# A change to a kernel

A Trainium2 kernel in raw Bass. Each change is traced through the code before it is run; then its result is given, and at the end why.

## The inputs

From the reference program:

~~~python
kernel_name = 'mk_flamingo_gated_d1_seqx_r2_bcf1f4'
~~~

The reference program's inputs, by name, type and shape:

~~~text
x: float32 [2, 1024, 2048]
ctx_4096: float32 [2, 2048, 2048]
g_xattn: float32 [1]
g_ffn: float32 [1]
L0_xattn_x1_scale: float32 [1]
L0_xattn_x1_zp: float32 [1]
L0_xattn_x2_scale: float32 [1]
L0_xattn_x2_zp: float32 [1]
L0_ffn_base_W: float32 [2048, 2048]
L0_ffn_router_W: float32 [8, 2048]
L0_ffn_lora_A: float32 [8, 2048, 16]
L0_ffn_lora_B: float32 [8, 16, 2048]
~~~

## The kernel

This version passes the check below. Parts that the changes do not touch are left out, as marked.

~~~python
import concourse.bass as bass
from concourse import mybir
from contextlib import ExitStack
F32 = mybir.dt.float32
F32R = mybir.dt.float32r
BF16 = mybir.dt.bfloat16
F16 = mybir.dt.float16
U8 = mybir.dt.uint8
ALU = mybir.AluOpType
ACT = mybir.ActivationFunctionType
AX = mybir.AxisListType
P = 128
D = 2048
TOK = 2048
K = D // P
NW = 512
NB = D // NW
GT = 512
G = TOK // GT
M = GT // P
TILES = G * M
ITS = G * NB
E, R = 8, 16
ER = E * R
AR = ER + E
TOP_K = 2
SCALING = 2.0
EPS = 1e-5
MID = 128.0
PK = 4
CP = K // PK
CTX_STEP = {0: 1, 1: 2, 2: 3, 5: 4, 6: 5, 7: 6, 8: 7}
WK = 2
WP = K // WK
WG = NB * WP
RING = 4
LEAD = 2 * RING
CHAIN_B = 50
KIB = 1024
class Chain:
    def __init__(self, eng, sem, base=0):
        self.eng, self.sem, self.base, self.n = eng, sem, base, 0
    def __call__(self, ins):
        self.n += 1
        ins.then_inc(self.sem, 1)
        self.eng.wait_ge(self.sem, self.base + self.n)
def build(nc, x, ctx, wt, ar, lb, scal, x1s, out):
    es = ExitStack()
    with es:
        top = nc.sbuf_base
        def at(name, off, shape, dt):
            return nc.alloc_sbuf_tensor_at(name, shape, dt, offset=off)
        def psum(name, shape, dt):
            return es.enter_context(nc.psum_tensor(name, shape, dt))
        def sem(name):
            return es.enter_context(nc.semaphore(name))
# ... lines 57 to 60 left out
        CTX = AT1 + 16 * KIB
        CST = CTX + 64 * KIB
        SMALL = CST + 20 * KIB
        LAST = SMALL + 21 * KIB
        xg = [at("x_group_even", XG0, [P, M, D], F32), at("x_group_odd", XG1, [P, M, D], F32)]
        aT = [at("aT_even", AT0, [P, K, GT], BF16), at("aT_odd", AT1, [P, K, GT], BF16)]
        ctxq = at("ctx_quant", CTX, [P, NB, K, NW], BF16)
        cst = [at(f"ctx_stage{s}", CST + 8 * KIB * s, [P, PK, NW], F32) for s in range(2)]
        cu8 = [at(f"ctx_u8_{s}", CST + 16 * KIB + 2 * KIB * s, [P, PK, NW], U8) for s in range(2)]
        anat = at("a_rows", SMALL, [P, D], BF16)
        xu8 = at("x_u8", SMALL + 4 * KIB, [P, D], U8)
        csum = at("ctx_part_sums", SMALL + 6 * KIB, [P, NB, NW], F16)
        half = at("ctx_half_sums", SMALL + 10 * KIB, [P, 2, NW], F16)
        quart = at("ctx_quarter_sums", SMALL + 12 * KIB, [P, NW], F16)
        colb = [at(f"col_term{s}", SMALL + 13 * KIB + 2 * KIB * s, [P, NW], F32) for s in range(2)]
        yev = [at(f"y_evac{s}", SMALL + 17 * KIB + 2 * KIB * s, [P, NW], F32) for s in range(2)]
# ... lines 77 to 79 left out
        hh = at("hT_hi", CTX, [P, K, GT], F32R)
        hl = at("hT_lo", CTX + 32 * KIB, [P, K, GT], F32R)
        arh = at("ar_hi", CST, [P, K, AR], F32R)
        arl = at("ar_lo", CST + 9 * KIB, [P, K, AR], F32R)
        bh = at("b_hi", AT1, [P, D], F32R)
        bl = at("b_lo", AT1 + 8 * KIB, [P, D], F32R)
        res = [at(f"residual{m}", SMALL + 2 * KIB * m, [P, NW], F32) for m in range(M)]
        mids = at("mid_scaled", SMALL + 8 * KIB, [P, M, E, R], F32)
        mth = at("midT_hi", SMALL + 10 * KIB, [P, GT], F32R)
        mtl = at("midT_lo", SMALL + 12 * KIB, [P, GT], F32R)
        mid = at("mid", SMALL + 14 * KIB, [P, M, AR], F32)
# ... lines 91 to 93 left out
        def keep(name, shape, dt, size):
            off, o[0] = o[0], o[0] + (size + 31) // 32 * 32
            return at(name, off, shape, dt)
        idf = keep("identity_f32", [P, P], F32, 512)
        idb = keep("identity_bf16", [P, P], BF16, 256)
        ones = keep("ones_f16", [P, P], F16, 256)
# ... lines 100 to 105 left out
        mv = keep("mean_var", [P, M, 2], F32, 32)
# ... lines 107 to 110 left out
        qs = keep("quant_scale_bias", [P, 4], F32, 16)
        asum = keep("a_row_sum", [P, 1], F32, 4)
        crow = keep("row_terms", [P, TILES], F32, 64)
# ... lines 114 to 120 left out
        s1, z1, s2, z2 = (sc[:, i:i + 1] for i in range(4))
        inv1, inv2, cg, d1, d2, cd1, cd2, ckd = (cst_[:, i:i + 1] for i in range(8))
        gate2 = th[:, 1:2]
        acc = [psum(f"acc{m}", [P, NW], F32) for m in range(M)]
        tpa = psum("aT_psum", [P, K, P], BF16)
        tpb = [tpa[:, 8 * s:8 * s + 8, :].rearrange("p a b -> p (a b)").bitcast(F32) for s in range(2)]
        colp = psum("col_psum", [P, NW], F32)
        s_const = sem("s_const")
# ... lines 129 to 135 left out
        qs_ready = sem("qs_ready")
        xu8_ready = sem("xu8_ready")
# ... lines 138 to 140 left out
        c_in = [sem(f"c_in{s}") for s in range(2)]
        cu8_ready = sem("cu8_ready")
        c_conv = sem("c_conv")
        block_ready = sem("block_ready")
        col_ready = sem("col_ready")
        colb_ready = sem("colb_ready")
        pool_add = sem("pool_add")
        pe_unit = sem("pe_unit")
        evac_done = sem("evac_done")
        x1_ready = sem("x1_ready")
        x1_stored = [sem(f"x1_stored{a}") for a in range(2)]
        s_chain_b = sem("s_chain_b")
# ... lines 153 to 164 left out
        ar_evac = sem("ar_evac")
# ... lines 166 to 173 left out
        out_ready = sem("out_ready")
        out_stored = [sem(f"out_stored{m}") for m in range(M)]
        def rows(t, g, m, n):
            return t[bass.ds(g * GT + m * P, P), n * NW:(n + 1) * NW]
        def w_piece(X):
            Y = X % WG
            k0, n = WK * (Y % WP), Y // WP
            return wt[k0 * P:(k0 + WK) * P, n * NW:(n + 1) * NW].rearrange("(k p) n -> p k n", p=P)
        def lead_piece(i):
            return 4 * AR if i < RING else NW
        block = es.enter_context(nc.Block())
        @block.sync
        def _(sp):
            def load_x(t):
                g, m = t // M, t % M
                if g >= 2:
                    sp.wait_ge(x1_stored[g % 2], 16 * NB * (g // 2))
                sp.dma_start(xg[g % 2][:, m, :], x[t * P:(t + 1) * P, :]).then_inc(x_in[g % 2][m], 16)
            def load_ctx(q):
                c, p = q // CP, q % CP
                b, n = c // NB, c % NB
                if q >= 2:
                    sp.wait_ge(cu8_ready, q - 1)
                src = ctx[b, p * PK * P:(p + 1) * PK * P, n * NW:(n + 1) * NW]
                sp.dma_start(cst[q % 2][:, :, :], src.rearrange("(k p) n -> p k n", p=P))\
                    .then_inc(c_in[q % 2], 16)
            def load_group(g):
                for m in range(M):
                    sp.dma_start(xg[0][:, m, :], x1s[bass.ds(g * GT + m * P, P), :])\
                        .then_inc(g_in[m], 16)
            def load_lead(i, slot):
                w = lead_piece(i)
                if i < RING:
                    src = ar[4 * i * P:4 * (i + 1) * P, :].rearrange("(k p) n -> p k n", p=P)
                    dst = wst[slot][:, 0:w].rearrange("p (k n) -> p k n", n=AR)
                else:
                    src, dst = lb[:, (i - RING) * NW:(i - RING + 1) * NW], wst[slot][:, 0:w]
                sp.dma_start(dst, src).then_inc(w_in[slot], 16)
            def load_w(X):
                sp.dma_start(wst[X % RING][:, :].rearrange("p (k n) -> p k n", n=NW), w_piece(X))\
                    .then_inc(w_in[X % RING], 16)
            def load_res(g, n):
                for m in range(M):
                    sp.dma_start(res[m][:, :], rows(x1s, g, m, n)).then_inc(r_in[m], 16)
            sp.dma_start(sc[:, :], scal).then_inc(s_const, 16)
            load_x(0)
            for p in range(CP):
                load_ctx(p)
                if p + 1 < M:
                    load_x(p + 1)
            load_x(M)
            for i in range(ITS):
                c = CTX_STEP.get(i)
                if c is not None:
                    for p in range(CP):
                        load_ctx(CP * c + p)
                if M + 1 + i < TILES:
                    load_x(M + 1 + i)
                if i == ITS - NB:
                    sp.wait_ge(x1_stored[0], 16 * NB * 2)
                    load_group(0)
                    sp.wait_ge(pe_unit, M * NB * (G - 1))
                    for r in range(RING):
                        load_lead(r, r)
# ... lines 238 to 246 left out
            def group(g, last):
                for j in range(NB):
                    for q in range(WP):
                        X = WP * j + RING + q
# ... lines 251 to 269 left out
        def _(pool):
# ... lines 271 to 273 left out
            pool.memset(tri[:, :, :], 1.0).then_inc(s_id, 1)
            pool.wait_ge(s_id, 4)
            for t in (idf, idb):
                pool.affine_select(out=t[:, :], in_=t[:, :], compare_op=ALU.not_equal, fill=1.0, base=0,
# ... lines 278 to 280 left out
            for i in range(ITS):
                g, n = i // NB, i % NB
                pool.wait_ge(colb_ready, i + 1)
                for m in range(M):
                    pool.wait_ge(xu8_ready, M * g + m + 1)
                    blk = xg[g % 2][:, m, n * NW:(n + 1) * NW]
                    pool.tensor_tensor(blk, blk, colb[i % 2][:, :], ALU.add).then_inc(pool_add, 1)
        @block.scalar
        def _(act):
            act.wait_ge(s_const, 16)
            act.activation(th[:, :], sc[:, 4:6], ACT.Tanh).then_inc(s_gate, 1)
            def std(t):
                act.wait_ge(var_ready, t + 1)
                act.activation(sd[:, 0:1], ve[:, 0:1], ACT.Sqrt).then_inc(std_ready, 1)
            def x_to_u8(t):
                act.wait_ge(qs_ready, t + 1)
                if t >= 1:
                    act.wait_ge(a_ready, t)
                act.activation(xu8[:, :], xg[(t // M) % 2][:, t % M, :], ACT.Identity,
                               scale=qs[:, 0:1], bias=qs[:, 1:2]).then_inc(xu8_ready, 1)
            def ctx_to_u8(q):
                act.wait_ge(c_in[q % 2], 16 * (q // 2 + 1))
                if q >= 2:
                    act.wait_ge(c_conv, q - 1)
                act.activation(cu8[q % 2][:, :, :], cst[q % 2][:, :, :], ACT.Identity,
                               scale=inv2, bias=z2).then_inc(cu8_ready, 1)
            def aT_copy(t):
                g, m = t // M, t % M
                act.wait_ge(tp_ready, t + 1)
                if g >= 2:
                    act.wait_ge(pe_unit, M * NB * (g - 1))
                act.activation(aT[g % 2][:, :, m * P:(m + 1) * P], tpa[:, :, :], ACT.Copy)\
                    .then_inc(aT_ready, 1)
            def evac(u):
                i, m = u // M, u % M
                t = M * (i // NB) + m
                act.wait_ge(pe_unit, u + 1)
                act.wait_ge(a_ready, t + 1)
                if u >= 2:
                    act.wait_ge(x1_ready, u - 1)
                act.activation(yev[u % 2][:, :], acc[m][:, :], ACT.Identity, scale=cg,
                               bias=crow[:, t:t + 1]).then_inc(evac_done, 1)
            def store_x1(i):
                g, n = i // NB, i % NB
                act.wait_ge(x1_ready, M * (i + 1))
                dst = x1s[g * GT:(g + 1) * GT, n * NW:(n + 1) * NW].rearrange("(m p) n -> p m n", p=P)
                act.dma_start(dst, xg[g % 2][:, :, n * NW:(n + 1) * NW]).then_inc(x1_stored[g % 2], 16)
            act.wait_ge(s_cst, 1)
            for t in range(M):
                std(t)
                x_to_u8(t)
                ctx_to_u8(t)
                aT_copy(t)
            for i in range(ITS):
                t, c = M + i, CTX_STEP.get(i)
                if i >= 1:
                    store_x1(i - 1)
                for m in range(M):
                    if c is not None:
                        ctx_to_u8(CP * c + m)
# ... lines 341 to 344 left out
                    evac(M * i + m)
                if t < TILES:
                    aT_copy(t)
                if i == ITS - NB:
                    act.wait_ge(var2_ready, 1)
                    act.activation(sd[:, :], ve[:, :], ACT.Sqrt).then_inc(std2_ready, 1)
                    for r in range(RING):
                        act.wait_ge(w_in[r], 16)
                        w = lead_piece(r)
                        act.activation(arh[:, 4 * r:4 * r + 4, :],
# ... lines 355 to 357 left out
            def w_hi(g, X, lead=LEAD):
                s = X % RING
                act.wait_ge(w_in[s], g * (16 * WG // RING) + 16 * ((lead + X) // RING + 1))
                if lead == LEAD:
                    act.wait_ge(w_used, g * WG + (X - RING + 1))
                act.activation(wh[s][:, :], wst[s][:, :], ACT.Copy).then_inc(wh_ready, 1)
            def b_hi(r):
                act.wait_ge(w_in[r], 16 * 3)
                act.activation(bh[:, r * NW:(r + 1) * NW], wst[r][:, 0:NW], ACT.Copy).then_inc(wh_ready, 1)
            def h_hi(g, k):
                act.wait_ge(t_ready, g * K + (k + 1))
                act.activation(hh[:, k, :], tpb[k % 2], ACT.Copy).then_inc(hh_ready, 1)
# ... lines 370 to 379 left out
            def group(g, last):
                act.wait_ge(lg_ready, g + 1)
                act.activation(ex[:, :, :], lg[:, :, :], ACT.Exp).then_inc(ex_ready, 1)
                for j in range(NB):
                    for q in range(WP):
# ... lines 385 to 393 left out
                        X = WP * j + RING + q
# ... lines 395 to 403 left out
        def _(dve):
# ... lines 405 to 413 left out
            link(dve.tensor_scalar(cd2, cg, d2, None, ALU.mult))
            dve.tensor_scalar(ckd, cd1, d2, float(D), ALU.mult, ALU.mult).then_inc(s_cst, 1)
            dve.wait_ge(s_cst, 1)
            def chunk_stats(chain, chunks, src):
                for c in range(D // NW):
                    chain(dve.bn_stats(chunks[:, 6 * c:6 * c + 6], src[:, c * NW:(c + 1) * NW]))
            def rstd(chain, w):
                chain(dve.reciprocal(rs[:, 0:w], sd[:, 0:w]))
                chain(dve.tensor_tensor(nt[:, 0:w], rs[:, 0:w], rs[:, 0:w], ALU.mult))
                chain(dve.tensor_tensor(nt[:, 0:w], nt[:, 0:w], ve[:, 0:w], ALU.mult))
                chain(dve.tensor_scalar(nt[:, 0:w], nt[:, 0:w], -0.5, 1.5, ALU.mult, ALU.add))
                chain(dve.tensor_tensor(rs[:, 0:w], rs[:, 0:w], nt[:, 0:w], ALU.mult))
            def x_stats(t):
                g, m = t // M, t % M
                dve.wait_ge(x_in[g % 2][m], 16 * (g // 2 + 1))
                chunk_stats(link, st[:, :], xg[g % 2][:, m, :])
                link(dve.bn_aggr(mv[:, 0, :], st[:, :]))
                dve.tensor_scalar(ve[:, 0:1], mv[:, 0, 1:2], EPS, None, ALU.add).then_inc(var_ready, 1)
            def x_scale(t):
                dve.wait_ge(std_ready, t + 1)
                rstd(link, 1)
                link(dve.tensor_scalar(qs[:, 0:1], rs[:, 0:1], inv1, None, ALU.mult))
                link(dve.tensor_scalar(qs[:, 2:3], mv[:, 0, 0:1], qs[:, 0:1], -1.0, ALU.mult, ALU.mult))
                dve.tensor_scalar(qs[:, 1:2], qs[:, 2:3], z1, None, ALU.add).then_inc(qs_ready, 1)
            def x_widen(t):
                dve.wait_ge(xu8_ready, t + 1)
                if t >= 1:
                    dve.wait_ge(tp_ready, t)
                link(dve.tensor_scalar(anat[:, :], xu8[:, :], -MID, 0.0, ALU.add, ALU.add,
                                       accum_out=asum[:, :]))
                dve.tensor_scalar(crow[:, t:t + 1], asum[:, :], cd2, ckd, ALU.mult, ALU.add)\
                    .then_inc(a_ready, 1)
            def ctx_widen(q):
                c, p = q // CP, q % CP
                n = c % NB
                dve.wait_ge(cu8_ready, q + 1)
                if c >= NB:
                    dve.wait_ge(pe_unit, M * (c + 1))
                dst = ctxq[:, n, PK * p:PK * (p + 1), :]
                dve.tensor_scalar(dst, cu8[q % 2][:, :, :], -MID, None, ALU.add).then_inc(c_conv, 1)
                dve.wait_ge(c_conv, q + 1)
                link(dve.tensor_tensor(half[:, :, :], dst[:, 0:2, :], dst[:, 2:4, :], ALU.add))
                to = csum[:, n, :] if p == 0 else quart[:, :]
                link(dve.tensor_tensor(to, half[:, 0, :], half[:, 1, :], ALU.add))
                if p:
                    ins = dve.tensor_tensor(csum[:, n, :], csum[:, n, :], quart[:, :], ALU.add)
                    if p == CP - 1:
                        ins.then_inc(block_ready, 1)
                    else:
                        link(ins)
            def col_term(i):
                dve.wait_ge(col_ready, i + 1)
                if i >= 2:
                    dve.wait_ge(pool_add, M * (i - 1))
                dve.tensor_scalar(colb[i % 2][:, :], colp[:, :], cd1, None, ALU.mult)\
                    .then_inc(colb_ready, 1)
            def x1_add(u):
                i, m = u // M, u % M
                g, n = i // NB, i % NB
                dve.wait_ge(evac_done, u + 1)
                dve.wait_ge(pool_add, u + 1)
                blk = xg[g % 2][:, m, n * NW:(n + 1) * NW]
                dve.tensor_tensor(blk, yev[u % 2][:, :], blk, ALU.add).then_inc(x1_ready, 1)
            for t in range(M):
# ... lines 478 to 480 left out
                ctx_widen(t)
            cb = Chain(dve, s_chain_b)
            def group_stats(chain, g, m):
                dve.wait_ge(g_in[m], g * 16 + 16)
                chunk_stats(chain, st2[:, m, :], xg[0][:, m, :])
            def group_mean_var(chain, m):
                chain(dve.bn_aggr(mv[:, m, :], st2[:, m, :]))
            def group_var(chain):
                dve.tensor_scalar(ve[:, :], mv[:, :, 1], EPS, None, ALU.add).then_inc(var2_ready, 1)
            def normalise(chain, m):
                blk = xg[0][:, m, :]
                ins = dve.tensor_scalar(blk, blk, mv[:, m, 0:1], rs[:, m:m + 1], ALU.subtract, ALU.mult)
                if m == M - 1:
                    ins.then_inc(xn_ready, 1)
                else:
                    chain(ins)
            for i in range(ITS):
                t, c = M + i, CTX_STEP.get(i)
                col_term(i)
                for m in range(M):
                    if c is not None:
                        ctx_widen(CP * c + m)
                    if m == 1 and t < TILES:
                        x_scale(t)
                    x1_add(M * i + m)
# ... lines 506 to 509 left out
                    if i == ITS - NB:
# ... lines 511 to 514 left out
                if i == ITS - NB + 1:
# ... lines 516 to 519 left out
                    for r in range(RING):
                        dve.wait_ge(wh_ready, r + 1)
                        w = lead_piece(r)
                        dve.tensor_tensor(arl[:, 4 * r:4 * r + 4, :],
                                          wst[r][:, 0:w].rearrange("p (k n) -> p k n", n=AR),
                                          arh[:, 4 * r:4 * r + 4, :].bitcast(F32), ALU.subtract)\
                            .then_inc(wl_ready, 1)
            def w_lo(g, X, lead=LEAD):
                s = X % RING
                dve.wait_ge(wh_ready, g * WG + (lead + X + 1))
                dve.tensor_tensor(wl[s][:, :], wst[s][:, :], wh[s][:, :].bitcast(F32), ALU.subtract)\
                    .then_inc(wl_ready, 1)
            def b_lo(r):
                dve.wait_ge(wh_ready, LEAD + r + 1)
                cols = slice(r * NW, (r + 1) * NW)
                dve.tensor_tensor(bl[:, cols], wst[r][:, 0:NW], bh[:, cols].bitcast(F32), ALU.subtract)\
                    .then_inc(wl_ready, 1)
            def h_lo(g, k):
                dve.wait_ge(hh_ready, g * K + (k + 1))
                dve.tensor_tensor(hl[:, k, :], tpb[k % 2], hh[:, k, :].bitcast(F32), ALU.subtract)\
                    .then_inc(hl_ready, 1)
# ... lines 541 to 548 left out
            def router(chain, g):
                for m in range(M):
                    dve.wait_ge(ar_done, g * M + (m + 1))
                    dve.tensor_copy(mid[:, m, :], acc[m][:, 0:AR]).then_inc(ar_evac, 1)
                dve.wait_ge(ar_evac, g * M + M)
                L = mid[:, :, ER:AR]
                chain(dve.tensor_reduce(mx[:, :], L, AX.X, ALU.max))
                dve.tensor_tensor(lg[:, :, :], L, mx[:, :].unsqueeze(2).to_broadcast([P, M, E]),
                                  ALU.subtract).then_inc(lg_ready, 1)
                for m in range(M):
                    lj = mid[:, m, ER:AR].unsqueeze(1).to_broadcast([P, E, E])
                    le = mid[:, m, ER:AR].unsqueeze(2).to_broadcast([P, E, E])
                    chain(dve.tensor_tensor(rank[:, m, :, :], lj, le, ALU.is_gt))
                    chain(dve.tensor_tensor(rankeq[:, m, :, :], lj, le, ALU.is_equal))
                    chain(dve.tensor_tensor(rankeq[:, m, :, :], rankeq[:, m, :, :], tri[:, :, :], ALU.mult))
                chain(dve.tensor_tensor(rank[:, :, :, :], rank[:, :, :, :], rankeq[:, :, :, :], ALU.add))
                chain(dve.tensor_reduce(rk[:, :, :], rank[:, :, :, :], AX.X, ALU.add))
                dve.wait_ge(ex_ready, g + 1)
                chain(dve.scalar_tensor_tensor(out=wsel[:, :, :], in0=rk[:, :, :], scalar=float(TOP_K),
                                               in1=ex[:, :, :], op0=ALU.is_lt, op1=ALU.mult))
                chain(dve.tensor_reduce(den[:, :], wsel[:, :, :], AX.X, ALU.add))
                chain(dve.reciprocal(den[:, :], den[:, :]))
                chain(dve.scalar_tensor_tensor(out=wsel[:, :, :], in0=wsel[:, :, :], scalar=SCALING,
                                               in1=den[:, :].unsqueeze(2).to_broadcast([P, M, E]),
                                               op0=ALU.mult, op1=ALU.mult))
                for m in range(M):
                    ins = dve.tensor_tensor(mids[:, m, :, :],
                                            mid[:, m, 0:ER].rearrange("p (e r) -> p e r", r=R),
                                            wsel[:, m, :].unsqueeze(2).to_broadcast([P, E, R]), ALU.mult)
                    if m == M - 1:
                        ins.then_inc(mids_ready, 1)
                    else:
                        chain(ins)
            def group(g, last):
                chain = Chain(dve, s_chain_b, g * CHAIN_B)
                router(chain, g)
                for j in range(NB):
                    for q in range(WP):
# ... lines 587 to 601 left out
                        X = WP * j + RING + q
# ... lines 603 to 608 left out
                    for m in range(M):
                        dve.wait_ge(acc_done, g * ITS + (M * j + m + 1))
                        dve.wait_ge(r_in[m], g * (16 * NB) + 16 * (j + 1))
                        dve.scalar_tensor_tensor(out=res[m][:, :], in0=acc[m][:, :], scalar=gate2,
                                                 in1=res[m][:, :], op0=ALU.mult, op1=ALU.add)\
                            .then_inc(out_ready, 1)
                assert last or chain.n == CHAIN_B, chain.n
            with dve.Fori(0, G - 1) as g:
# ... lines 617 to 619 left out
        def _(pe):
            pe.wait_ge(s_id, 7)
            def transpose_a(t):
                pe.wait_ge(a_ready, t + 1)
                if t >= 1:
                    pe.wait_ge(aT_ready, t)
                for k in range(K):
                    ins = pe.transpose(tpa[:, k, :], anat[:, k * P:(k + 1) * P], idb[:, :])
                ins.then_inc(tp_ready, 1)
            for t in range(M):
                transpose_a(t)
            for i in range(ITS):
                g, n = i // NB, i % NB
                pe.wait_ge(block_ready, NB * (g // 2) + n + 1)
                if i >= 1:
                    pe.wait_ge(colb_ready, i)
                pe.matmul(colp[:, :], ones[:, :], csum[:, n, :], start=True, stop=True).then_inc(col_ready, 1)
                for m in range(M):
                    u = M * i + m
                    pe.wait_ge(aT_ready, M * g + m + 1)
                    if i >= 1:
                        pe.wait_ge(evac_done, u - M + 1)
                    for k in range(K):
                        ins = pe.matmul(acc[m][:, :], aT[g % 2][:, k, m * P:(m + 1) * P], ctxq[:, n, k, :],
                                        start=(k == 0), stop=(k == K - 1))
                    ins.then_inc(pe_unit, 1)
                if M + i < TILES:
                    transpose_a(M + i)
            def three(out_, lh, ll, rh, rl, first, final):
                pe.matmul(out_, lh, rh, start=first, stop=False)
                pe.matmul(out_, lh, rl, start=False, stop=False)
                return pe.matmul(out_, ll, rh, start=False, stop=final)
            def transpose_h(g, k):
                if k == 0:
                    pe.wait_ge(xn_ready, g + 1)
                if not (isinstance(g, int) and k < 2):
                    pe.wait_ge(hl_ready, g * K + (k - 1))
                for m in range(M):
                    ins = pe.transpose(tpb[k % 2][:, m * P:(m + 1) * P], xg[0][:, m, k * P:(k + 1) * P],
                                       idf[:, :])
                ins.then_inc(t_ready, 1)
            def tok(m):
                return slice(m * P, (m + 1) * P)
            def ar_slice(g, k):
                if k == 0:
                    pe.wait_ge(wl_ready, RING)
                pe.wait_ge(hl_ready, g * K + (k + 1))
                for m in range(M):
                    if k == 0:
                        if isinstance(g, int):
                            pe.wait_ge(evac_done, M * (ITS - 1) + m + 1)
                        else:
                            pe.wait_ge(out_ready, g * ITS + (m + 1 - M))
                    ins = three(acc[m][:, 0:AR], hh[:, k, tok(m)], hl[:, k, tok(m)],
                                arh[:, k, :], arl[:, k, :], k == 0, k == K - 1)
                    if k == K - 1:
                        ins.then_inc(ar_done, 1)
            transpose_h(0, 0)
            transpose_h(0, 1)
# ... lines 679 to 682 left out
            def group(g, last):
                for j in range(NB):
                    for q in range(WP):
                        X = WP * j + q
                        s = X % RING
                        pe.wait_ge(wl_ready, g * WG + (LEAD + X + 1))
                        for kk in range(WK):
                            k = WK * q + kk
                            cols = slice(kk * NW, (kk + 1) * NW)
                            for m in range(M):
                                if k == 0 and j == 0:
                                    pe.wait_ge(ar_evac, g * M + (m + 1))
                                elif k == 0:
                                    pe.wait_ge(out_ready, g * ITS + (M * (j - 1) + m + 1))
                                ins = three(acc[m][:, :], hh[:, k, tok(m)], hl[:, k, tok(m)],
                                            wh[s][:, cols], wl[s][:, cols], k == 0, False)
                            if kk == WK - 1:
                                ins.then_inc(w_used, 1)
                            if j == NB - 1 and not last:
                                transpose_h(g + 1, k)
                        if j == 0 and q == 3:
                            pe.wait_ge(mids_ready, g + 1)
                            for m in range(M):
                                ins = pe.transpose(colp[:, tok(m)],
                                                   mids[:, m, :, :].rearrange("p e r -> p (e r)"), idf[:, :])
                            ins.then_inc(mt_ready, 1)
                    cols = slice(j * NW, (j + 1) * NW)
                    if j == 0:
                        pe.wait_ge(mtl_ready, g + 1)
                    for m in range(M):
                        three(acc[m][:, :], mth[:, tok(m)], mtl[:, tok(m)], bh[:, cols], bl[:, cols],
                              False, True).then_inc(acc_done, 1)
                if not last:
                    for k in range(K):
# ... lines 717 to 720 left out
def kernel(x, ctx_4096, g_xattn, g_ffn, L0_xattn_x1_scale, L0_xattn_x1_zp, L0_xattn_x2_scale,
# ... lines 722 to 736 left out
    nc = bacc.Bacc("TRN2", target_bir_lowering=False, num_devices=1)
    args = [nc.dram_tensor(n, a.shape, F32, kind="ExternalInput").ap() for n, a in arrays.items()]
    args.append(nc.dram_tensor("x1_scratch", (TOK, D), F32, kind="Internal").ap())
    args.append(nc.dram_tensor("out_0", (TOK, D), F32, kind="ExternalOutput").ap())
# ... lines 741 to 744 left out
~~~

## The check

Each version is built for the chip and then run in the instruction-level simulator with its race detector on. The run must end, and the outputs must be finite and agree with the reference within bounds. A version can fail by a data race, a semaphore race, a deadlock, NaN or inf, wrong values, a read of memory that it has not written, or a refusal by the build. The simulator fills memory that was never written with NaN and refuses most reads of bytes that still belong to an earlier tile.

## Change 1, to the kernel above

~~~diff
--- before.py
+++ after.py
@@ -29,21 +29,28 @@
 MID = 128.0
 PK = 4
 CP = K // PK
-CTX_STEP = {0: 1, 1: 2, 2: 3, 5: 4, 6: 5, 7: 6, 8: 7}
+CS = 3
 WK = 2
 WP = K // WK
 WG = NB * WP
 RING = 4
 LEAD = 2 * RING
-CHAIN_B = 50
+CHAIN_B = 54
 KIB = 1024
+PIECES_IN = {0: 4, 1: 4, 2: 4, 5: 3, 6: 3, 7: 3, 8: 3, 9: 2, 10: 2}
+PIECES = {i: [CP + sum(PIECES_IN.get(h, 0) for h in range(i)) + e for e in range(PIECES_IN.get(i, 0))]
+          for i in range(ITS)}
 class Chain:
     def __init__(self, eng, sem, base=0):
         self.eng, self.sem, self.base, self.n = eng, sem, base, 0
-    def __call__(self, ins):
+    def signal(self, ins):
         self.n += 1
         ins.then_inc(self.sem, 1)
+    def wait(self):
         self.eng.wait_ge(self.sem, self.base + self.n)
+    def __call__(self, ins):
+        self.signal(ins)
+        self.wait()
 def build(nc, x, ctx, wt, ar, lb, scal, x1s, out):
     es = ExitStack()
     with es:
@@ -60,27 +67,24 @@
         AT1 = AT0 + 16 * KIB
         CTX = AT1 + 16 * KIB
         CST = CTX + 64 * KIB
-        SMALL = CST + 20 * KIB
-        LAST = SMALL + 21 * KIB
+        SMALL = CST + 28 * KIB
+        LAST = SMALL + 22 * KIB
         xg = [at("x_group_even", XG0, [P, M, D], F32), at("x_group_odd", XG1, [P, M, D], F32)]
         aT = [at("aT_even", AT0, [P, K, GT], BF16), at("aT_odd", AT1, [P, K, GT], BF16)]
         ctxq = at("ctx_quant", CTX, [P, NB, K, NW], BF16)
-        cst = [at(f"ctx_stage{s}", CST + 8 * KIB * s, [P, PK, NW], F32) for s in range(2)]
-        cu8 = [at(f"ctx_u8_{s}", CST + 16 * KIB + 2 * KIB * s, [P, PK, NW], U8) for s in range(2)]
+        cst = [at(f"ctx_stage{s}", CST + 8 * KIB * s, [P, PK, NW], F32) for s in range(CS)]
+        cu8 = [at(f"ctx_u8_{s}", CST + 24 * KIB + 2 * KIB * s, [P, PK, NW], U8) for s in range(2)]
         anat = at("a_rows", SMALL, [P, D], BF16)
         xu8 = at("x_u8", SMALL + 4 * KIB, [P, D], U8)
         csum = at("ctx_part_sums", SMALL + 6 * KIB, [P, NB, NW], F16)
-        half = at("ctx_half_sums", SMALL + 10 * KIB, [P, 2, NW], F16)
-        quart = at("ctx_quarter_sums", SMALL + 12 * KIB, [P, NW], F16)
-        colb = [at(f"col_term{s}", SMALL + 13 * KIB + 2 * KIB * s, [P, NW], F32) for s in range(2)]
-        yev = [at(f"y_evac{s}", SMALL + 17 * KIB + 2 * KIB * s, [P, NW], F32) for s in range(2)]
+        tree = at("ctx_tree_sums", SMALL + 10 * KIB, [P, K // 2, NW], F16)
+        colb = [at(f"col_term{s}", SMALL + 18 * KIB + 2 * KIB * s, [P, NW], F32) for s in range(2)]
         wst = [at(f"w_stage{s}", AT0 + 4 * KIB * s, [P, WK * NW], F32) for s in range(RING)]
         wh = [at(f"w_hi{s}", XG1 + 8 * KIB * s, [P, WK * NW], F32R) for s in range(RING)]
         wl = [at(f"w_lo{s}", XG1 + 8 * KIB * s + 4 * KIB, [P, WK * NW], F32R) for s in range(RING)]
         hh = at("hT_hi", CTX, [P, K, GT], F32R)
         hl = at("hT_lo", CTX + 32 * KIB, [P, K, GT], F32R)
-        arh = at("ar_hi", CST, [P, K, AR], F32R)
-        arl = at("ar_lo", CST + 9 * KIB, [P, K, AR], F32R)
+        arw = at("ar_hi_lo", CST, [P, K, 2, AR], F32R)
         bh = at("b_hi", AT1, [P, D], F32R)
         bl = at("b_lo", AT1 + 8 * KIB, [P, D], F32R)
         res = [at(f"residual{m}", SMALL + 2 * KIB * m, [P, NW], F32) for m in range(M)]
@@ -125,6 +129,9 @@
         tpa = psum("aT_psum", [P, K, P], BF16)
         tpb = [tpa[:, 8 * s:8 * s + 8, :].rearrange("p a b -> p (a b)").bitcast(F32) for s in range(2)]
         colp = psum("col_psum", [P, NW], F32)
+        acc0b = psum("acc0_odd", [P, NW], F32)
+        def bank(j, m):
+            return acc0b if m == 0 and j % 2 else acc[m]
         s_const = sem("s_const")
         s_gate = sem("s_gate")
         s_cst = sem("s_cst")
@@ -138,7 +145,8 @@
         a_ready = sem("a_ready")
         tp_ready = sem("tp_ready")
         aT_ready = sem("aT_ready")
-        c_in = [sem(f"c_in{s}") for s in range(2)]
+        xr_ready = sem("xr_ready")
+        c_in = [sem(f"c_in{s}") for s in range(CS)]
         cu8_ready = sem("cu8_ready")
         c_conv = sem("c_conv")
         block_ready = sem("block_ready")
@@ -146,7 +154,6 @@
         colb_ready = sem("colb_ready")
         pool_add = sem("pool_add")
         pe_unit = sem("pe_unit")
-        evac_done = sem("evac_done")
         x1_ready = sem("x1_ready")
         x1_stored = [sem(f"x1_stored{a}") for a in range(2)]
         s_chain_b = sem("s_chain_b")
@@ -192,11 +199,11 @@
             def load_ctx(q):
                 c, p = q // CP, q % CP
                 b, n = c // NB, c % NB
-                if q >= 2:
-                    sp.wait_ge(cu8_ready, q - 1)
+                if q >= CS:
+                    sp.wait_ge(cu8_ready, q - CS + 1)
                 src = ctx[b, p * PK * P:(p + 1) * PK * P, n * NW:(n + 1) * NW]
-                sp.dma_start(cst[q % 2][:, :, :], src.rearrange("(k p) n -> p k n", p=P))\
-                    .then_inc(c_in[q % 2], 16)
+                sp.dma_start(cst[q % CS][:, :, :], src.rearrange("(k p) n -> p k n", p=P))\
+                    .then_inc(c_in[q % CS], 16)
             def load_group(g):
                 for m in range(M):
                     sp.dma_start(xg[0][:, m, :], x1s[bass.ds(g * GT + m * P, P), :])\
@@ -221,14 +228,13 @@
                 load_ctx(p)
                 if p + 1 < M:
                     load_x(p + 1)
-            load_x(M)
             for i in range(ITS):
-                c = CTX_STEP.get(i)
-                if c is not None:
-                    for p in range(CP):
-                        load_ctx(CP * c + p)
-                if M + 1 + i < TILES:
-                    load_x(M + 1 + i)
+                for q in PIECES[i][:1]:
+                    load_ctx(q)
+                if M + i < TILES:
+                    load_x(M + i)
+                for q in PIECES[i][1:]:
+                    load_ctx(q)
                 if i == ITS - NB:
                     sp.wait_ge(x1_stored[0], 16 * NB * 2)
                     load_group(0)
@@ -278,11 +284,22 @@
                                    pattern=[[-1, P]], channel_multiplier=1).then_inc(s_id, 1)
             pool.affine_select(out=tri[:, :, :], in_=tri[:, :, :], compare_op=ALU.is_gt, fill=0.0, base=0,
                                pattern=[[1, E], [-1, E]], channel_multiplier=0).then_inc(s_id, 1)
+            def ctx_widen(q):
+                c, p = q // CP, q % CP
+                pool.wait_ge(cu8_ready, q + 1)
+                if c >= NB:
+                    pool.wait_ge(pe_unit, M * (c + 1))
+                pool.tensor_scalar(ctxq[:, c % NB, PK * p:PK * (p + 1), :], cu8[q % 2][:, :, :], -MID, 1.0,
+                                   ALU.add, ALU.mult).then_inc(c_conv, 1)
+            for q in range(CP):
+                ctx_widen(q)
             for i in range(ITS):
                 g, n = i // NB, i % NB
-                pool.wait_ge(colb_ready, i + 1)
-                for m in range(M):
-                    pool.wait_ge(xu8_ready, M * g + m + 1)
+                for m in range(M):
+                    for q in PIECES[i][m:m + 1]:
+                        ctx_widen(q)
+                    pool.wait_ge(colb_ready, i + 1)
+                    pool.wait_ge(xr_ready, M * g + m + 1)
                     blk = xg[g % 2][:, m, n * NW:(n + 1) * NW]
                     pool.tensor_tensor(blk, blk, colb[i % 2][:, :], ALU.add).then_inc(pool_add, 1)
         @block.scalar
@@ -299,10 +316,10 @@
                 act.activation(xu8[:, :], xg[(t // M) % 2][:, t % M, :], ACT.Identity,
                                scale=qs[:, 0:1], bias=qs[:, 1:2]).then_inc(xu8_ready, 1)
             def ctx_to_u8(q):
-                act.wait_ge(c_in[q % 2], 16 * (q // 2 + 1))
+                act.wait_ge(c_in[q % CS], 16 * (q // CS + 1))
                 if q >= 2:
                     act.wait_ge(c_conv, q - 1)
-                act.activation(cu8[q % 2][:, :, :], cst[q % 2][:, :, :], ACT.Identity,
+                act.activation(cu8[q % 2][:, :, :], cst[q % CS][:, :, :], ACT.Identity,
                                scale=inv2, bias=z2).then_inc(cu8_ready, 1)
             def aT_copy(t):
                 g, m = t // M, t % M
@@ -311,15 +328,10 @@
                     act.wait_ge(pe_unit, M * NB * (g - 1))
                 act.activation(aT[g % 2][:, :, m * P:(m + 1) * P], tpa[:, :, :], ACT.Copy)\
                     .then_inc(aT_ready, 1)
-            def evac(u):
-                i, m = u // M, u % M
-                t = M * (i // NB) + m
-                act.wait_ge(pe_unit, u + 1)
+            def row_term(t):
                 act.wait_ge(a_ready, t + 1)
-                if u >= 2:
-                    act.wait_ge(x1_ready, u - 1)
-                act.activation(yev[u % 2][:, :], acc[m][:, :], ACT.Identity, scale=cg,
-                               bias=crow[:, t:t + 1]).then_inc(evac_done, 1)
+                tile = xg[(t // M) % 2][:, t % M, :]
+                act.activation(tile, tile, ACT.Identity, bias=crow[:, t:t + 1]).then_inc(xr_ready, 1)
             def store_x1(i):
                 g, n = i // NB, i % NB
                 act.wait_ge(x1_ready, M * (i + 1))
@@ -331,27 +343,29 @@
                 x_to_u8(t)
                 ctx_to_u8(t)
                 aT_copy(t)
+                row_term(t)
             for i in range(ITS):
-                t, c = M + i, CTX_STEP.get(i)
+                t = M + i
                 if i >= 1:
                     store_x1(i - 1)
                 for m in range(M):
-                    if c is not None:
-                        ctx_to_u8(CP * c + m)
+                    for q in PIECES[i][m:m + 1]:
+                        ctx_to_u8(q)
                     if m == 1 and t < TILES:
                         std(t)
                     if m == 2 and t < TILES:
                         x_to_u8(t)
-                    evac(M * i + m)
+                    if m == 2 and 1 <= i and t - 1 < TILES:
+                        aT_copy(t - 1)
                 if t < TILES:
-                    aT_copy(t)
+                    row_term(t)
                 if i == ITS - NB:
                     act.wait_ge(var2_ready, 1)
                     act.activation(sd[:, :], ve[:, :], ACT.Sqrt).then_inc(std2_ready, 1)
                     for r in range(RING):
                         act.wait_ge(w_in[r], 16)
                         w = lead_piece(r)
-                        act.activation(arh[:, 4 * r:4 * r + 4, :],
+                        act.activation(arw[:, 4 * r:4 * r + 4, 0, :],
                                        wst[r][:, 0:w].rearrange("p (k n) -> p k n", n=AR), ACT.Copy)\
                             .then_inc(wh_ready, 1)
             store_x1(ITS - 1)
@@ -416,7 +430,8 @@
             dve.wait_ge(s_cst, 1)
             def chunk_stats(chain, chunks, src):
                 for c in range(D // NW):
-                    chain(dve.bn_stats(chunks[:, 6 * c:6 * c + 6], src[:, c * NW:(c + 1) * NW]))
+                    chain.signal(dve.bn_stats(chunks[:, 6 * c:6 * c + 6], src[:, c * NW:(c + 1) * NW]))
+                chain.wait()
             def rstd(chain, w):
                 chain(dve.reciprocal(rs[:, 0:w], sd[:, 0:w]))
                 chain(dve.tensor_tensor(nt[:, 0:w], rs[:, 0:w], rs[:, 0:w], ALU.mult))
@@ -433,8 +448,8 @@
                 dve.wait_ge(std_ready, t + 1)
                 rstd(link, 1)
                 link(dve.tensor_scalar(qs[:, 0:1], rs[:, 0:1], inv1, None, ALU.mult))
-                link(dve.tensor_scalar(qs[:, 2:3], mv[:, 0, 0:1], qs[:, 0:1], -1.0, ALU.mult, ALU.mult))
-                dve.tensor_scalar(qs[:, 1:2], qs[:, 2:3], z1, None, ALU.add).then_inc(qs_ready, 1)
+                dve.scalar_tensor_tensor(out=qs[:, 1:2], in0=mv[:, 0, 0:1], scalar=qs[:, 0:1], in1=z1,
+                                         op0=ALU.mult, op1=ALU.subtract, reverse1=True).then_inc(qs_ready, 1)
             def x_widen(t):
                 dve.wait_ge(xu8_ready, t + 1)
                 if t >= 1:
@@ -443,43 +458,36 @@
                                        accum_out=asum[:, :]))
                 dve.tensor_scalar(crow[:, t:t + 1], asum[:, :], cd2, ckd, ALU.mult, ALU.add)\
                     .then_inc(a_ready, 1)
-            def ctx_widen(q):
-                c, p = q // CP, q % CP
-                n = c % NB
-                dve.wait_ge(cu8_ready, q + 1)
-                if c >= NB:
-                    dve.wait_ge(pe_unit, M * (c + 1))
-                dst = ctxq[:, n, PK * p:PK * (p + 1), :]
-                dve.tensor_scalar(dst, cu8[q % 2][:, :, :], -MID, None, ALU.add).then_inc(c_conv, 1)
-                dve.wait_ge(c_conv, q + 1)
-                link(dve.tensor_tensor(half[:, :, :], dst[:, 0:2, :], dst[:, 2:4, :], ALU.add))
-                to = csum[:, n, :] if p == 0 else quart[:, :]
-                link(dve.tensor_tensor(to, half[:, 0, :], half[:, 1, :], ALU.add))
-                if p:
-                    ins = dve.tensor_tensor(csum[:, n, :], csum[:, n, :], quart[:, :], ALU.add)
-                    if p == CP - 1:
+            def ctx_sums(c):
+                dve.wait_ge(c_conv, CP * (c + 1))
+                src, w = ctxq[:, c % NB, :, :], K // 2
+                while w:
+                    dst = tree[:, 0:w, :] if w > 1 else csum[:, c % NB, :].unsqueeze(1)
+                    ins = dve.tensor_tensor(dst, src[:, 0:w, :], src[:, w:2 * w, :], ALU.add)
+                    if w > 1:
+                        link(ins)
+                    else:
                         ins.then_inc(block_ready, 1)
-                    else:
-                        link(ins)
+                    src, w = tree, w // 2
             def col_term(i):
                 dve.wait_ge(col_ready, i + 1)
                 if i >= 2:
                     dve.wait_ge(pool_add, M * (i - 1))
                 dve.tensor_scalar(colb[i % 2][:, :], colp[:, :], cd1, None, ALU.mult)\
                     .then_inc(colb_ready, 1)
-            def x1_add(u):
+            def evac(u):
                 i, m = u // M, u % M
                 g, n = i // NB, i % NB
-                dve.wait_ge(evac_done, u + 1)
+                dve.wait_ge(pe_unit, u + 1)
                 dve.wait_ge(pool_add, u + 1)
                 blk = xg[g % 2][:, m, n * NW:(n + 1) * NW]
-                dve.tensor_tensor(blk, yev[u % 2][:, :], blk, ALU.add).then_inc(x1_ready, 1)
+                dve.scalar_tensor_tensor(out=blk, in0=acc[m][:, :], scalar=cg, in1=blk, op0=ALU.mult,
+                                         op1=ALU.add).then_inc(x1_ready, 1)
             for t in range(M):
                 x_stats(t)
                 x_scale(t)
                 x_widen(t)
-                ctx_widen(t)
-            cb = Chain(dve, s_chain_b)
+            ctx_sums(0)
             def group_stats(chain, g, m):
                 dve.wait_ge(g_in[m], g * 16 + 16)
                 chunk_stats(chain, st2[:, m, :], xg[0][:, m, :])
@@ -495,18 +503,19 @@
                 else:
                     chain(ins)
             for i in range(ITS):
-                t, c = M + i, CTX_STEP.get(i)
+                t = M + i
                 col_term(i)
                 for m in range(M):
-                    if c is not None:
-                        ctx_widen(CP * c + m)
                     if m == 1 and t < TILES:
                         x_scale(t)
-                    x1_add(M * i + m)
+                    evac(M * i + m)
                     if m == 0 and t < TILES:
                         x_stats(t)
                     if m == 2 and t < TILES:
                         x_widen(t)
+                    for q in PIECES[i][m:m + 1]:
+                        if q % CP == CP - 1:
+                            ctx_sums(q // CP)
                     if i == ITS - NB:
                         group_stats(link, 0, m)
                         group_mean_var(link, m)
@@ -520,9 +529,9 @@
                     for r in range(RING):
                         dve.wait_ge(wh_ready, r + 1)
                         w = lead_piece(r)
-                        dve.tensor_tensor(arl[:, 4 * r:4 * r + 4, :],
+                        dve.tensor_tensor(arw[:, 4 * r:4 * r + 4, 1, :],
                                           wst[r][:, 0:w].rearrange("p (k n) -> p k n", n=AR),
-                                          arh[:, 4 * r:4 * r + 4, :].bitcast(F32), ALU.subtract)\
+                                          arw[:, 4 * r:4 * r + 4, 0, :].bitcast(F32), ALU.subtract)\
                             .then_inc(wl_ready, 1)
             def w_lo(g, X, lead=LEAD):
                 s = X % RING
@@ -549,7 +558,11 @@
             def router(chain, g):
                 for m in range(M):
                     dve.wait_ge(ar_done, g * M + (m + 1))
-                    dve.tensor_copy(mid[:, m, :], acc[m][:, 0:AR]).then_inc(ar_evac, 1)
+                    chain.signal(dve.tensor_copy(mid[:, m, :], acc[m][:, 0:AR]))
+                chain.wait()
+                for m in range(M):
+                    dve.tensor_tensor(mid[:, m, :], acc[m][:, AR:2 * AR], mid[:, m, :], ALU.add)\
+                        .then_inc(ar_evac, 1)
                 dve.wait_ge(ar_evac, g * M + M)
                 L = mid[:, :, ER:AR]
                 chain(dve.tensor_reduce(mx[:, :], L, AX.X, ALU.max))
@@ -609,7 +622,7 @@
                     for m in range(M):
                         dve.wait_ge(acc_done, g * ITS + (M * j + m + 1))
                         dve.wait_ge(r_in[m], g * (16 * NB) + 16 * (j + 1))
-                        dve.scalar_tensor_tensor(out=res[m][:, :], in0=acc[m][:, :], scalar=gate2,
+                        dve.scalar_tensor_tensor(out=res[m][:, :], in0=bank(j, m)[:, :], scalar=gate2,
                                                  in1=res[m][:, :], op0=ALU.mult, op1=ALU.add)\
                             .then_inc(out_ready, 1)
                 assert last or chain.n == CHAIN_B, chain.n
@@ -626,25 +639,30 @@
                 for k in range(K):
                     ins = pe.transpose(tpa[:, k, :], anat[:, k * P:(k + 1) * P], idb[:, :])
                 ins.then_inc(tp_ready, 1)
-            for t in range(M):
-                transpose_a(t)
+            transpose_a(0)
             for i in range(ITS):
                 g, n = i // NB, i % NB
-                pe.wait_ge(block_ready, NB * (g // 2) + n + 1)
-                if i >= 1:
-                    pe.wait_ge(colb_ready, i)
-                pe.matmul(colp[:, :], ones[:, :], csum[:, n, :], start=True, stop=True).then_inc(col_ready, 1)
+                c = NB * (g // 2) + n
+                pe.wait_ge(c_conv, CP * (c + 1))
                 for m in range(M):
                     u = M * i + m
                     pe.wait_ge(aT_ready, M * g + m + 1)
                     if i >= 1:
-                        pe.wait_ge(evac_done, u - M + 1)
+                        pe.wait_ge(x1_ready, u - M + 1)
                     for k in range(K):
                         ins = pe.matmul(acc[m][:, :], aT[g % 2][:, k, m * P:(m + 1) * P], ctxq[:, n, k, :],
                                         start=(k == 0), stop=(k == K - 1))
                     ins.then_inc(pe_unit, 1)
-                if M + i < TILES:
-                    transpose_a(M + i)
+                    if m == 0:
+                        pe.wait_ge(block_ready, c + 1)
+                        if i >= 1:
+                            pe.wait_ge(colb_ready, i)
+                        pe.matmul(colp[:, :], ones[:, :], csum[:, n, :], start=True, stop=True)\
+                            .then_inc(col_ready, 1)
+                    if i == 0 and m + 1 < M:
+                        transpose_a(m + 1)
+                    if m == 1 and M <= M + i - 1 < TILES:
+                        transpose_a(M + i - 1)
             def three(out_, lh, ll, rh, rl, first, final):
                 pe.matmul(out_, lh, rh, start=first, stop=False)
                 pe.matmul(out_, lh, rl, start=False, stop=False)
@@ -667,11 +685,13 @@
                 for m in range(M):
                     if k == 0:
                         if isinstance(g, int):
-                            pe.wait_ge(evac_done, M * (ITS - 1) + m + 1)
-                        else:
+                            pe.wait_ge(x1_ready, M * (ITS - 1) + m + 1)
+                        elif m > 0:
                             pe.wait_ge(out_ready, g * ITS + (m + 1 - M))
-                    ins = three(acc[m][:, 0:AR], hh[:, k, tok(m)], hl[:, k, tok(m)],
-                                arh[:, k, :], arl[:, k, :], k == 0, k == K - 1)
+                    both = arw[:, k, :, :].rearrange("p s n -> p (s n)")
+                    pe.matmul(acc[m][:, 0:2 * AR], hh[:, k, tok(m)], both, start=(k == 0), stop=False)
+                    ins = pe.matmul(acc[m][:, 0:2 * AR], hl[:, k, tok(m)], both, start=False,
+                                    stop=(k == K - 1))
                     if k == K - 1:
                         ins.then_inc(ar_done, 1)
             transpose_h(0, 0)
@@ -692,9 +712,11 @@
                             for m in range(M):
                                 if k == 0 and j == 0:
                                     pe.wait_ge(ar_evac, g * M + (m + 1))
-                                elif k == 0:
+                                elif k == 0 and m > 0:
                                     pe.wait_ge(out_ready, g * ITS + (M * (j - 1) + m + 1))
-                                ins = three(acc[m][:, :], hh[:, k, tok(m)], hl[:, k, tok(m)],
+                                elif k == 0 and j > 1:
+                                    pe.wait_ge(out_ready, g * ITS + (M * (j - 2) + 1))
+                                ins = three(bank(j, m)[:, :], hh[:, k, tok(m)], hl[:, k, tok(m)],
                                             wh[s][:, cols], wl[s][:, cols], k == 0, False)
                             if kk == WK - 1:
                                 ins.then_inc(w_used, 1)
@@ -710,7 +732,7 @@
                     if j == 0:
                         pe.wait_ge(mtl_ready, g + 1)
                     for m in range(M):
-                        three(acc[m][:, :], mth[:, tok(m)], mtl[:, tok(m)], bh[:, cols], bl[:, cols],
+                        three(bank(j, m)[:, :], mth[:, tok(m)], mtl[:, tok(m)], bh[:, cols], bl[:, cols],
                               False, True).then_inc(acc_done, 1)
                 if not last:
                     for k in range(K):
@@ -734,7 +756,7 @@
         "in_scal": np.broadcast_to(np.concatenate([np.asarray(s).reshape(1) for s in scal])[None, :], (P, 6)),
     }
     arrays = {n: np.ascontiguousarray(a) for n, a in arrays.items()}
-    nc = bacc.Bacc("TRN2", target_bir_lowering=False, num_devices=1)
+    nc = bacc.Bacc("TRN2", target_bir_lowering=False, num_devices=1, dynamic_dma_scratch_size=4096)
     args = [nc.dram_tensor(n, a.shape, F32, kind="ExternalInput").ap() for n, a in arrays.items()]
     args.append(nc.dram_tensor("x1_scratch", (TOK, D), F32, kind="Internal").ap())
     args.append(nc.dram_tensor("out_0", (TOK, D), F32, kind="ExternalOutput").ap())
~~~

### Trace

1. The hunks, in order.
   - Constants: `CTX_STEP` becomes `CS = 3`, `PIECES_IN` and `PIECES`. `CHAIN_B` goes 50 to 54. `Chain` splits into `signal` and `wait`.
   - SBUF: three `cst` slots, `cu8` at CST+24K, `tree` at SMALL+10K, `colb` at SMALL+18K. `yev`, `half` and `quart` go. `arw` replaces `arh` and `arl`.
   - PSUM: `acc0b` and `bank(j, m)`.
   - Semaphores: `xr_ready` added, `c_in` gets three, `evac_done` removed.
   - SP: `load_ctx` runs modulo `CS`, with a new load order.
   - Pool: takes `ctx_widen`, and waits `xr_ready` before the adds.
   - ScalarE: `evac` goes, `row_term` comes, and `aT_copy(t - 1)` moves to m == 2 of the loop.
   - VectorE: `ctx_sums`, `evac` from PSUM, fused `qs` bias, batched `bn_stats`, two-part router evacuation.
   - PE: `transpose_a(0)` alone up front, a `c_conv` wait, `colp` after m == 0, the other transposes inside the loop, wide router matmuls, `bank`.
   - `Bacc`: scratch of 4096.

2. PSUM space. `acc` takes 4 banks, `tpa` is 16·128·2 = 4096 B or 2 banks, `colp` 1 and `acc0b` 1. That is 8 of 8, so it fits.

3. SBUF space. The fixed regions come to 32+32+16+16+64+28+22 = 210 KiB. Before they were 201 KiB, so growth is 9 KiB, while the scratch argument names 4 KiB against the 16 KiB carveout given in the Trainium skill's SBUF page. That returns 12 KiB. The `keep` total is partly unseen, but it fitted before and growth is below the return. Inside SMALL, `tree` is 8·512·2 = 8 KiB, from 10K to 18K, and `colb` ends at 22K. `arw` is 16·272·4 = 17408 B and stays below `cu8` at 24K.

4. Piece table. CP = 16/4 = 4. `PIECES_IN` sums to 12+12+4 = 28, so pieces 4 to 31 are covered. Iteration 0 gets 4..7, iteration 5 gets 16..18, iteration 10 gets 30 and 31. PE at i = 8 wants `c_conv` 20, and piece 19 is in iteration 6. At i = 11 it wants 32, and piece 31 is in iteration 10. The table supplies every chunk in time.

5. Start-up of the five queues. Could the smaller PE prologue starve someone? Walk each queue.
   - SP: x tile 0, ctx piece 0, x tile 1, ctx 1, x 2, ctx 2, x 3, then `load_ctx(3)` waits `cu8_ready` ≥ 1.
   - VectorE: `x_stats(0)`, `x_scale(0)`, `x_widen(0)`; `a_ready` = 1.
   - PE: `transpose_a(0)` gives `tp_ready` = 1. It enters i = 0 with g = n = c = 0 and meets `pe.wait_ge(c_conv, CP * (c + 1))`, which is `c_conv` ≥ 4.
   - ScalarE at t = 0: `x_to_u8(0)`, `ctx_to_u8(0)` makes `cu8_ready` 1, `aT_copy(0)` needs `tp_ready` 1 and passes, then `row_term(0)`.
   - Pool: `ctx_widen(0)` makes `c_conv` 1.

6. ScalarE at t = 1. `std(1)` and `x_to_u8(1)` pass, since VectorE supplies `var_ready` 2 and `qs_ready` 2. `ctx_to_u8(1)` waits `c_in[1]` ≥ 16 and makes `cu8_ready` 2. Pool raises `c_conv` to 2. Then `aT_copy(1)` executes `act.wait_ge(tp_ready, t + 1)`, that is `tp_ready` ≥ 2.

7. Who supplies `tp_ready` 2? Only `ins.then_inc(tp_ready, 1)` in `transpose_a` does. The call for tile 1 is `if i == 0 and m + 1 < M: transpose_a(m + 1)`, after the m = 0 matmuls of iteration 0 and so after the `c_conv` ≥ 4 wait.

8. Can `c_conv` reach 4 without ScalarE? Its only increment is Pool's `ctx_widen(q)`, and q = 3 waits `cu8_ready` ≥ 4. `cu8_ready` is raised only by `ctx_to_u8`, and pieces 2 and 3 follow `aT_copy(1)` in ScalarE's loop `for t in range(M)`. The hunk keeps that order, `ctx_to_u8(t)`, `aT_copy(t)`, then the new `row_term(t)`; only in the main loop does `aT_copy` move. Waits sit in each engine's own stream, so nothing behind them can pass. `c_conv` stays at 2.

9. The cycle: PE waits for `c_conv` 4, Pool for `cu8_ready` 3, ScalarE for `tp_ready` 2, PE again. VectorE gets through `x_widen(1)` only if `tp_ready` ≥ 1, which holds, then stops at tile 2 or 3's handshakes. It raises neither `tp_ready` nor `c_conv`, so it cannot help. The old code had all four `transpose_a` calls before any context wait, and that property is the one lost. No transfer timing alters these counts.

10. The remaining places.
   - `qs` bias: reversed subtraction gives z1 − mean·scale, the same value as before.
   - `ctx_sums`: widths 8, 4, 2, 1, linked between levels. Sums of 16 values within ±128 stay within 2048, exact in F16.
   - Chain count: the router adds four signals, 50 + 4 = 54, matching the assertion.
   - Router: columns 0..135 and 136..271 hold products with the high and low weights, and adding them gives the wanted sum. Each add has only one PSUM input, within the PSUM page's limit.
   - `bank`: `acc0b` is rewritten at j = 3 after `out_ready` 5, which covers j = 1. For the next group, m = 1 of `ar_slice` waits for g·16 − 2, past the (g−1)·16 + 13 that read `acc0b`. `acc[0]` from j = 2 is covered by the j = 3, m = 1 wait for 10.
   - `csum[0]` rewrite for c = 4 happens in iteration 6, after `col_ready` 7, past PE's read at i = 4.

11. `link` is defined in lines left out; `chain.signal` needs it to be a `Chain`, which its use as `chain` beside `Chain` objects fits. The file's rest gives no firm ground for a build refusal.

12. Weighing. The start-up cycle of step 9 is certain on every schedule and is met before any loop iteration finishes, ahead of any value or race. The forecast is that the run stops with PE at `c_conv` ≥ 4 and ScalarE at `tp_ready` ≥ 2: a deadlock.

Verdict before the run: it deadlocks (chance of passing: 2 in 100).

### Result

The version deadlocked.

~~~text
DeadlockException: Deadlock detected!
simulate(): machine quiescent with 18 timeline(s) still parked — deadlock:
  core 0 I-132: parked on SemWait { wait: SyncWait { sync_type: semaphore, id: 124, ant_name: Some("cu8_ready"), wait_mode: sem_ge_imm, wait_value: Some(3), wait_reg: None }, receive_overhead_ns: 0 }
  core 0 I-1831: parked on SemWait { wait: SyncWait { sync_type: semaphore, id: 114, ant_name: Some("std_ready"), wait_mode: sem_ge_imm, wait_value: Some(3), wait_reg: None }, receive_overhead_ns: 7 }
  core 0 I-3313: parked on SemWait { wait: SyncWait { sync_type: semaphore, id: 125, ant_name: Some("c_conv"), wait_mode: sem_ge_imm, wait_value: Some(4), wait_reg: None }, receive_overhead_ns: 12 }
  core 0 I-617: parked on SemWait { wait: SyncWait { sync_type: semaphore, id: 124, ant_name: Some("cu8_ready"), wait_mode: sem_ge_imm, wait_value: Some(3), wait_reg: None }, receive_overhead_ns: 35 }
[cut]
~~~

## Trying a fix

Step 9 found it. In the message, c_conv 4 is PE's wait, cu8_ready 3 is Pool's piece 2 and SP's load_ctx(5), and std_ready 3 is VectorE's x_scale(2); ScalarE's tp_ready 2 is likely in the cut part. All four transposes must precede PE's c_conv wait.

~~~diff
--- before.py
+++ after.py
@@ -640,5 +640,6 @@
                     ins = pe.transpose(tpa[:, k, :], anat[:, k * P:(k + 1) * P], idb[:, :])
                 ins.then_inc(tp_ready, 1)
-            transpose_a(0)
+            for t in range(M):
+                transpose_a(t)
             for i in range(ITS):
                 g, n = i // NB, i % NB
@@ -660,6 +661,4 @@
                         pe.matmul(colp[:, :], ones[:, :], csum[:, n, :], start=True, stop=True)\
                             .then_inc(col_ready, 1)
-                    if i == 0 and m + 1 < M:
-                        transpose_a(m + 1)
                     if m == 1 and M <= M + i - 1 < TILES:
                         transpose_a(M + i - 1)
~~~

With four transposes up front, ScalarE reaches pieces 1 to 3, Pool brings c_conv to 4, and PE enters iteration 0. transpose_a(4) still comes in iteration 1, so tp_ready keeps its count. The main-loop handshakes recount without a cycle, and later pieces arrive before their chunks. No space changes. The remaining risk is a race or value fault in the router, the new banks or unseen lines, hidden so far by the early stop. Chance of passing: 85 in 100.

The patched version passed the check.

The patched version passed, so the start-up deadlock is cured; it was not run on a chip. It gives up the interleaving of transposes 1 to 3 with iteration 0's matmuls in PE's stream. "All four transposes must precede" is false: piece 3 follows `aT_copy(2)`, so `c_conv` 4 needs three; `transpose_a(3)` could stay behind it. ScalarE's wait was a stated guess, but the printed waits bear it out: Pool at `cu8_ready` 3 and VectorE at `std_ready` 3 place ScalarE after `ctx_to_u8(1)` and before `std(2)`, and `row_term(1)` has its `a_ready` 2, so only `aT_copy(1)` can hold it.

## Why change 1 failed

The rule comes from the code: each stream holds at its own wait, and no increment outside the cycle exists. In the kernel before the change, all four `transpose_a` calls preceded any context wait.

A second cycle stood behind the first: `transpose_a(1)` also followed `block_ready` 1, whose `ctx_sums(0)` comes after `x_widen(2)`, which needs `tp_ready` 2. The restored prologue removes both. A chip would hang too (not run).

The trace in hindsight. Steps 6 to 8 decided it, and they hold. The run settles step 9's open "tile 2 or 3's handshakes" as tile 2. The trace did not note the second cycle through `block_ready` and `ctx_sums(0)`. The failing run settled nothing about the router, bank and `csum` checks; the patched version passed with those lines in place, which agrees with step 10 but tests no hunk alone. Step 3 rested in part on the unseen `keep` total and step 11 on the unseen definition of `link`; the patched version built and ran with both.

To carry over. When start-up work on one engine is moved behind a new wait, list the other engines' prologue waits it fed, and check that the new wait's whole increment chain can finish before that work runs.
